# A change to a kernel

A Trainium2 kernel in raw Bass. Each change is traced through the code before it is run; then its result is given, and at the end why.

## The inputs

From the reference program:

~~~python
kernel_name = 'mk_gnn_resnorm_d1_gnn_r64_e632d4'
_drawn_inputs = setup_inputs
def setup_inputs(seed: int=0):
    np.random.seed(seed)
    _w = jnp.asarray
    def _rec_inputs():
        import jax
        import jax.numpy as jnp
        _gk = jax.random.key(seed)
        x = -0.000202 + 1 * jax.random.normal(jax.random.fold_in(_gk, 1), (100000, 64), jnp.float32)
        src = jax.random.randint(jax.random.fold_in(_gk, 2), (50000,), 0, 100000, jnp.int32)
        dst = jnp.minimum((100000 * jax.random.uniform(jax.random.fold_in(_gk, 3), (50000,)) ** 2.0).astype(jnp.int32), 99999)
        _o = jnp.argsort(dst, stable=True)
        src = src[_o]
        dst = dst[_o]
        edge_attr_32 = 0.000189758 + 1.00013 * jax.random.normal(jax.random.fold_in(_gk, 12), (50000, 32), jnp.float32)
        return (x, src, dst, edge_attr_32)
    x, src, dst, edge_attr_32 = _rec_inputs()
    def _L0_gnn_setup():
        import jax, jax.numpy as jnp
        import numpy as np
        N = 100000
        E = 25000
        ENC_EDGE = 32
        ENC_NODE = 64
        HIDDEN = 128
        key = jax.random.key(seed)
        ks = jax.random.split(key, 8)
        x = jax.random.normal(ks[0], (N, ENC_NODE), dtype=jnp.float32)
        edge_index = jax.random.randint(ks[1], (2, E), 0, N, dtype=jnp.int64)
        edge_attr = jax.random.normal(ks[2], (E, ENC_EDGE), dtype=jnp.float32)
        u = jax.random.normal(ks[3], (256, ENC_NODE), dtype=jnp.float32)
        batch = jax.random.randint(ks[4], (N,), 0, 256, dtype=jnp.int64)
        in1 = ENC_EDGE + ENC_NODE
        lim1 = float(np.sqrt(6.0 / (in1 + HIDDEN)))
        W1 = jax.random.uniform(ks[5], (in1, HIDDEN), minval=-lim1, maxval=lim1, dtype=jnp.float32)
        b1 = jnp.full((HIDDEN,), 0.01, dtype=jnp.float32)
        in2 = HIDDEN + ENC_NODE
        lim2 = float(np.sqrt(6.0 / (in2 + ENC_NODE)))
        W2 = jax.random.uniform(ks[6], (in2, ENC_NODE), minval=-lim2, maxval=lim2, dtype=jnp.float32)
        b2 = jnp.full((ENC_NODE,), 0.01, dtype=jnp.float32)
        return {'x': x, 'edge_index': edge_index, 'edge_attr': edge_attr, 'u': u, 'batch': batch, 'W1': W1, 'b1': b1, 'W2': W2, 'b2': b2}
    _L0_gnn_all = _L0_gnn_setup()
    _L0_gnn_in = {k: v for k, v in _L0_gnn_all.items() if k in ('u', 'W1', 'b1', 'W2', 'b2')}
    del _L0_gnn_all
    return {'x': x, 'src': src, 'dst': dst, 'edge_attr_32': edge_attr_32, 'L0_gnn_u': _L0_gnn_in['u'], 'L0_gnn_W1': _L0_gnn_in['W1'], 'L0_gnn_b1': _L0_gnn_in['b1'], 'L0_gnn_W2': _L0_gnn_in['W2'], 'L0_gnn_b2': _L0_gnn_in['b2']}
def setup_inputs(seed=0):
    import zlib
    import numpy as np
    out = dict(_drawn_inputs(seed))
    spreads = {'L0_gnn_b1': (0.009999999776482582, 0.2), 'L0_gnn_b2': (0.009999999776482582, 0.2)}
    factors = {}
    for name, (base, spread) in spreads.items():
        noise = np.random.default_rng([zlib.crc32(name.encode()), seed]).standard_normal(out[name].shape)
        drawn = base * np.exp(spread * noise) if base else spread * noise
        out[name] = jnp.asarray(drawn.astype(out[name].dtype))
    for name, factor in factors.items():
        out[name] = (out[name] * factor).astype(out[name].dtype)
    return out
~~~

## The kernel

This version passes the check below. Parts that the changes do not touch are left out, as marked.

~~~python
import numpy as np
import concourse.bass as bass
from concourse import mybir
from contextlib import ExitStack
N, C = 100000, 64
E, CE = 50000, 32
H = 128
P = 128
F = C + CE + 1
CB = 4
BATCHES = 98
CHUNKS = BATCHES * CB
# ... lines 13 to 15 left out
A = 2
GN = A * P
G = 4
BN = G * GN
BLOCKS = -(-N // BN)
PAIRS = BLOCKS // 2
STEP = 2 * G + 2
LAG = 2
AHEAD = 2.125
LOW = BLOCKS * GN
HIGH = G - 1
LOW_ROUND = PAIRS // 2
HIGH_CHUNK = (LOW_ROUND + 1) * 2 * CB
SLOTS = 3 + 2 * HIGH
TAKEN = (3, 2, 2, 2)
SLOT = (0, 3, 5, 7)
LOOP_FROM = (5, 2, 2, 2)
CUT = LOW + (HIGH * (BLOCKS - 1) + 1) * GN
CUT_PARTS = (N - CUT) // A
FAR = float(1 << 20)
# ... lines 36 to 38 left out
def gnn_residual_layernorm(nc, x, src, dst, edge_attr, W1, b1, W2, b2, out, scratch):
    f32, bf16, i32 = mybir.dt.float32, mybir.dt.bfloat16, mybir.dt.int32
    ALU, ACT, AX = mybir.AluOpType, mybir.ActivationFunctionType, mybir.AxisListType
    ctx = ExitStack()
    with ctx:
# ... lines 44 to 47 left out
        def sem(name):
            return ctx.enter_context(nc.semaphore(name))
        def sem2(name):
            return [sem(f"{name}{h}") for h in range(2)]
        ident = sb("ident", [P, P])
        ones = sb("ones", [P, P])
        ones_bf = sb("ones_bf", [65, P], bf16)
# ... lines 55 to 63 left out
        wz = sb("wz", [F, C])
        wx = sb("wx", [P, P])
        wsum = sb("wsum", [P, 4])
        b2rows = sb("b2rows", [65, 1, C], bf16)
        least = sb("least", [P, 4])
        most = sb("most", [P, 4])
# ... lines 70 to 72 left out
        far_first = sb("far_first", [P, G])
        last = sb("last", [P, G])
# ... lines 75 to 97 left out
        z_window = [sb(f"z_window{h}", [P, SLOTS, 3 * C], bf16) for h in range(2)]
        z_further = sb("z_further", [P, 2, 3 * C], bf16)
        square = sb("square", [P, G * A, C], bf16)
        y_sb = [sb(f"y_sb{h}", [P, G * A, C]) for h in range(2)]
        sumsq = sb("sumsq", [P, 2, G * A])
        std = sb("std", [P, 2, G * A])
        rstd = sb("rstd", [P, 2, G * A])
# ... lines 105 to 110 stand in the diff
        below, holds = (buf[:, 0:CHUNKS] for buf in x_t)
        chunk_up, chunk_down = (
            buf[:, 0:8, :].rearrange("p s q -> p (s q)").bitcast(f32)[:, 0:CHUNKS] for buf in z_window)
        score, least_row, most_row = (
            onehot[n // 2][:, 4 * (n % 2):4 * (n % 2) + 4].rearrange("p s a q -> p (s a q)").bitcast(f32)[:, 0:CHUNKS]
            for n in range(3))
        w1aug, w1aug_t, w2_agg, b2c, b2r, b2part = (
# ... lines 118 to 123 stand in the diff
        ps_x = [ps(f"ps_x{h}", [P, 512]) for h in range(2)]
        ps_z = ps("ps_z", [P, 2 * CB * C])
        z_rest = ps("z_rest", [P, 2 * CB * C])[:, :].rearrange("p (k c) -> p k c", c=C)
        ps_y = [ps(f"ps_y{h}", [P, 512]) for h in range(2)]
        ps_a, ps_b = ps_y
        s_const = sem("consts_made")
        s_index_clear = sem("index_buffers_cleared")
        s_clear = sem("buffers_cleared")
        s_ident = sem("ident_step")
        s_wload = sem("weights_loaded")
        s_srcload = sem("src_loaded")
        s_dstload = sem("dst_loaded")
        s_w = sem("weight_step_pe")
        s_dve = sem("dve_step")
        s_ckf = sem("indices_as_float")
        s_idx_t = sem("indices_transposed")
        s_idx = sem("index_tables_ready")
        s_diag = sem("diag_ready")
        s_rows = sem("bound_rows_done")
        s_bound = sem("bounds_ready")
        s_steps = sem("steps_ready")
        s_stored_steps = sem("steps_stored")
        s_loaded_steps = sem("steps_loaded")
        s_wready = sem("weights_ready")
        s_first_diag = sem("first_diag_ready")
# ... lines 149 to 154 stand in the diff
        feat_ready = sem2("feat_t_ready")
        z_done = sem2("z_in_psum")
        z_high = sem("z_high_part")
        z_left = sem("z_rest_ready")
        z_mid = sem("z_middle_part")
        z_kept = sem("z_kept")
        x_loaded = sem2("x_loaded")
        x_used = sem2("x_transposed")
        x_ready = sem2("x_t_ready")
        hots_used = sem2("onehots_used")
        hot_ready = sem("onehot_ready")
        window_ready = sem("z_window_ready")
        window2_ready = sem("z_window_of_further_chunks_ready")
# ... lines 168 to 174 stand in the diff
        s_units_t = sem("units_transposed")
        s_lacking = sem("lacking_ready")
        out_ready = sem2("out_ready")
        yout_free = sem2("yout_free")
        out_stored = sem2("out_stored")
# ... lines 180 to 183 left out
        def read_units(kind, k):
            row = units_row[0:1, k - 1:k + 1] if isinstance(k, int) else units_row[0:1, bass.ds(k - 1, 2)]
            _, (done, now) = nc.values_load_multi_w_load_instructions(
                row, engines=[kind], min_val=0, max_val=PAIRS,
                skip_runtime_bounds_check_because="the table is made within these bounds")
            return done, now
        def run_units(eng, done, now, unit):
            with eng.If(now > done):
                at = eng.alloc_register(None)
# ... lines 193 to 199 left out
        def low_part(t, b):
            at = (BLOCKS - 1 - b) * GN
            return t[at:at + GN, :].rearrange("(p a) c -> p (a c)", p=P, a=A)
        def high_part(t, b):
            at = LOW + (BLOCKS - 1 - b) * HIGH * GN
# ... lines 205 to 212 left out
        def chunk_at(k):
            at = k % 2 * (2 * CB * LOW_ROUND + CB) + (2 * CB * LOW_ROUND - CB * k)
            if isinstance(k, int):
                return at
            return nc.s_assert_within(at, 0, CHUNKS - 2 * CB, skip_runtime_bounds_check_because="rounds end with the last")
# ... lines 218 to 222 left out
        def _(sp):
            sp.wait_ge(s_index_clear, 2)
            rows = CHUNKS - CB - 3 * P
            for ck, ap, loaded in ((src_ck, src, s_srcload), (dst_ck, dst, s_dstload)):
                sp.dma_start(ck[:, 0:3, :], ap[0:3 * P * P].rearrange("(t p f) -> p t f", t=3, p=P)).then_inc(loaded, 16)
                sp.dma_start(ck[0:rows, 3, :], ap[3 * P * P:LAST_EDGES + TWICE].rearrange("(p f) -> p f", p=rows)).then_inc(loaded, 16)
                if ap is src:
                    sp.dma_start(src_ck[rows:rows + CB - 1, 3, :], src[LAST_EDGES:E].rearrange("(p f) -> p f", f=P)).then_inc(loaded, 16)
# ... lines 231 to 235 left out
            sp.dma_start(w1aug[0:C + CE, :], W1[:, :]).then_inc(s_wload, 16)
            sp.dma_start(w1aug[C + CE:F, :], b1.rearrange("(o f) -> o f", o=1)).then_inc(s_wload, 16)
            sp.dma_start(w2_agg[:, :], W2[C:C + H, :]).then_inc(s_wload, 16)
            for r in range(A):
                sp.dma_start(wx[r * C:(r + 1) * C, r * C:(r + 1) * C], W2[0:C, :]).then_inc(s_wload, 16)
            for r in range(3):
                sp.dma_start(b2c[32 * r:32 * r + 1, :], b2.rearrange("(o f) -> o f", o=1)).then_inc(s_wload, 16)
# ... lines 243 to 260 left out
            def free_yout(k, h):
                if k > 0:
                    sp.wait_ge(out_stored[h], 16 * transfers(k, h))
                sp.sem_inc(yout_free[h])
# ... lines 265 to 274 left out
            for h in range(2):
                sp.sem_inc(yout_free[h])
            for k in range(1, PAIRS + 1):
                for h in range(2):
                    if k < PAIRS:
                        load_x(k, h)
                    else:
                        sp.wait_ge(x_used[h], PAIRS)
                        sp.sem_inc(x_loaded[h], 32)
# ... lines 284 to 295 left out
        def _(pool):
            nc.gpsimd.memset(src_ck[:, :, :], 0).then_inc(s_index_clear, 1)
            nc.gpsimd.memset(dst_ck[:, :, :], -1).then_inc(s_index_clear, 1)
            nc.gpsimd.memset(wx[:, :], 0.0).then_inc(s_clear, 1)
            nc.gpsimd.memset(b2c[:, :], 0.0).then_inc(s_clear, 1)
# ... lines 301 to 304 left out
            nc.gpsimd.memset(ident[:, :], 0.0).then_inc(s_ident, 1)
            pool.wait_ge(s_ident, 1)
            nc.gpsimd.affine_select(out=ident[:, :], in_=ident[:, :], compare_op=ALU.not_equal, fill=1.0,
                                    base=0, pattern=[[-1, P]], channel_multiplier=1).then_inc(s_const, 1)
            nc.gpsimd.memset(ones[:, :], 1.0).then_inc(s_const, 1)
            nc.gpsimd.memset(ones_bf[:, :], 1.0).then_inc(s_const, 1)
            nc.gpsimd.memset(b2rows[:, :, :], 0.0).then_inc(s_const, 1)
            nc.gpsimd.memset(eps[:, :], EPS).then_inc(s_const, 1)
            nc.gpsimd.iota(node_of_col[:, :, :], pattern=[[1, A], [A, P]], base=0, channel_multiplier=0,
                           allow_small_or_imprecise_dtypes=True).then_inc(s_const, 1)
            bases = group_base[:, :].rearrange("p (b g) -> p b g", g=G)
            top, top_high = (BLOCKS - 1) * GN, LOW + (BLOCKS - 1) * HIGH * GN
            nc.gpsimd.iota(bases[:, :, 0:1], pattern=[[-GN, BLOCKS], [0, 1]], base=top, channel_multiplier=0,
                           allow_small_or_imprecise_dtypes=True).then_inc(s_const, 1)
            nc.gpsimd.iota(bases[:, :, 1:G], pattern=[[-HIGH * GN, BLOCKS], [GN, HIGH]], base=top_high, channel_multiplier=0,
                           allow_small_or_imprecise_dtypes=True).then_inc(s_const, 1)
            nc.gpsimd.iota(block_base[:, 0:1], pattern=[[0, 1]], base=top, channel_multiplier=-GN,
                           allow_small_or_imprecise_dtypes=True).then_inc(s_const, 1)
            nc.gpsimd.iota(block_base[:, 1:G], pattern=[[GN, HIGH]], base=top_high, channel_multiplier=-HIGH * GN,
                           allow_small_or_imprecise_dtypes=True).then_inc(s_const, 1)
            nc.gpsimd.iota(chunk_up, pattern=[[1, CHUNKS]], base=1, channel_multiplier=0,
                           allow_small_or_imprecise_dtypes=True).then_inc(s_const, 1)
            nc.gpsimd.iota(chunk_down, pattern=[[-1, CHUNKS]], base=512, channel_multiplier=0,
                           allow_small_or_imprecise_dtypes=True).then_inc(s_const, 1)
            nc.gpsimd.iota(chunk_of_row[:, :, :], pattern=[[P, 4], [-1, 3]], base=0, channel_multiplier=1,
                           allow_small_or_imprecise_dtypes=True).then_inc(s_const, 1)
            nc.gpsimd.iota(round_chunks[:, :], pattern=[[1, PAIRS]], base=0, channel_multiplier=0,
                           allow_small_or_imprecise_dtypes=True).then_inc(s_const, 1)
            nc.gpsimd.iota(round_no[:, :], pattern=[[0, 1]], base=-1, channel_multiplier=1,
                           allow_small_or_imprecise_dtypes=True).then_inc(s_const, 1)
            nc.gpsimd.iota(blocks_left[:, :], pattern=[[0, 1]], base=BLOCKS, channel_multiplier=-1,
                           allow_small_or_imprecise_dtypes=True).then_inc(s_const, 1)
            nc.gpsimd.iota(odd_unit[:, :], pattern=[[0, 1]], base=2, channel_multiplier=1,
                           allow_small_or_imprecise_dtypes=True).then_inc(s_const, 1)
            pool.wait_ge(s_idx, 1)
            def gather(k, h):
                wait_rounds(pool, gathered[h], k, 16 * CB)
                if k >= 2:
                    pool.wait_ge(feat_used[h], k - 1)
                for c in range(CB):
                    col = chunk_at(k) + h * CB + c
                    nc.gpsimd.indirect_dma_start(
                        out=feat[h][:, feat_at(k) + c, 0:C], out_offset=None, in_=x[:, :],
                        in_offset=bass.IndirectOffsetOnAxis(ap=src_idx[:, col:col + 1], axis=0)).then_inc(gathered[h], 16)
# ... lines 349 to 352 left out
        def _(pe):
# ... lines 354 to 357 left out
            for s in range(2):
                pe.sem_inc(hotx_used[s])
                pe.sem_inc(hots_used[s])
                pe.sem_inc(y_done[s])
            def turn(k, h, half=None):
                half = k % 2 if half is None else half
                pe.wait_ge(gathered[h], 16 * CB * (k + 1))
                pe.wait_ge(ea_loaded[h], 16 * (k + 1))
                wait_rounds(pe, feat_ready[h], k)
                for c in range(CB):
                    tr = nc.tensor.transpose(ps_t[h][0:F, c * P:(c + 1) * P], feat[h][:, half * CB + c, :], ident[:, :])
                tr.then_inc(feat_used[h], 1)
            def message(k, h):
                pe.wait_ge(feat_ready[h], k + 1)
                wait_rounds(pe, z_left, k)
                for c in range(CB):
                    mm = nc.tensor.matmul(ps_z[:, (h * CB + c) * C:(h * CB + c + 1) * C], feat_t[h][:, c * P:(c + 1) * P], wz[:, :],
                                          start=True, stop=True)
                mm.then_inc(z_done[h], 1)
            def edge_round(k):
                if isinstance(k, int):
                    turn(k, 0)
                    turn(k, 1)
                else:
                    for half in range(2):
                        with pe.If(k % 2 > 0 if half else k % 2 < 1):
                            for h in range(2):
                                turn(k, h, half=half)
                for h in range(2):
                    message(k - 1, h)
            pe.wait_ge(s_const, 1)
            pe.wait_ge(s_ckf, 1)
            for t in range(4):
                tr = nc.tensor.transpose(ps_t[0][:, t * P:(t + 1) * P], src_ckf[:, t, :], ident[:, :])
            tr.then_inc(s_idx_t, 1)
            pe.wait_ge(s_ckf, 2)
            for t in range(4):
                tr = nc.tensor.transpose(ps_t[1][:, t * P:(t + 1) * P], dst_ckf[:, t, :], ident[:, :])
# ... lines 396 to 415 stand in the diff
            mm.then_inc(s_first_rows, 1)
            pe.wait_ge(s_lacking, 1)
            nc.tensor.transpose(ps_a[0:PAIRS, 0:P], lacking[:, :], ident[:, :]).then_inc(s_units_t, 1)
            def turn_x(k, h):
                pe.wait_ge(x_loaded[h], 16 * transfers(k + 1, h))
                wait_rounds(pe, x_ready[h], k)
                for g in range(G):
                    tr = nc.tensor.transpose(ps_x[h][:, g * P:(g + 1) * P], xin[h][:, g, :], ident[:, :])
                tr.then_inc(x_used[h], 1)
            def block_sum(k, h):
# ... lines 426 to 444 stand in the diff
                    slots_sum(g, TAKEN[g])
                with pe.If(further > 0):
                    with pe.If(further > looped):
# ... lines 448 to 451 left out
                        done = pe.snap(pairs_done)
                        for s in range(2):
                            pe.wait_ge(hotx_ready[s], done)
# ... lines 455 to 461 stand in the diff
                        _, pairs = load_steps(mybir.EngineType.PE, b, G + 2, G, CHUNKS // 2)
                        for g in range(G):
                            with pe.If(pairs[g] > 0):
                                with pe.Fori(0, pairs[g]) as n:
                                    nc.tensor.reg_add(pairs_done, pairs_done, 1)
                                    done = pe.snap(pairs_done)
                                    chunk = nc.s_assert_within(
                                        pe.snap(firsts[g] + 2 * n), 0, CHUNKS - 2 - LOOP_FROM[g],
                                        skip_runtime_bounds_check_because="the table of steps ends every range before the last chunk")
                                    for s in range(2):
                                        pe.wait_ge(hotx_ready[s], done)
                                        for a in range(A):
# ... lines 474 to 480 stand in the diff
                for g in range(1, G - 1):
                    dense(g)
                dense(G - 1).then_inc(y_done[h], 1)
                turn_x(k + 1, h)
            def unit(u):
                for h in range(2):
# ... lines 487 to 492 stand in the diff
                    mm = nc.tensor.matmul(bank[:, 0:BLOCKS * groups], dst_ckf[:, t, :], picks[:, s, t, 0:BLOCKS * groups],
                                          start=(t == 0), stop=(t == 3))
                mm.then_inc(s_picked, 1)
            edge_round(LAG + 1)
# ... lines 497 to 502 stand in the diff
                for_units(pe, mybir.EngineType.PE, k - LAG, unit)
            edge_round(PAIRS - 1)
            for_units(pe, mybir.EngineType.PE, PAIRS - 1 - LAG, unit)
# ... lines 506 to 510 left out
        def _(act):
            def keep_feat(k, h):
                act.wait_ge(feat_used[h], k + 1)
                wait_rounds(act, z_done[h], k)
                nc.scalar.activation(feat_t[h][:, :], ps_t[h][0:F, :], ACT.Copy).then_inc(feat_ready[h], 1)
            def load_ea(k, h):
                if isinstance(k, int):
                    b = chunk_at(k) // CB + h
                    batch, chunks = (ea_batches[b], CB) if b < BATCHES - 1 else (ea_last, CB - 1)
                else:
                    b = k % 2 * (2 * LOW_ROUND + 1) + (2 * LOW_ROUND + h - k)
                    b = nc.s_assert_within(b, 0, BATCHES - 2, skip_runtime_bounds_check_because="rounds end with the last")
                    batch, chunks = ea_batches[b], CB
                act.dma_start(feat[h][:, bass.ds(feat_at(k), chunks), C:C + CE], batch).then_inc(ea_loaded[h], 16)
            def z_highs(k):
                for h in range(2):
                    act.wait_ge(z_done[h], k + 1)
                nc.scalar.activation(z[:, bass.ds(chunk_at(k), 2 * CB), 0, :],
                                     ps_z[:, :].rearrange("p (k c) -> p k c", c=C), ACT.Copy).then_inc(z_high, 1)
            def z_mids(k):
                act.wait_ge(z_left, k + 1)
                nc.scalar.activation(z[:, bass.ds(chunk_at(k), 2 * CB), 1, :], z_rest, ACT.Copy).then_inc(z_mid, 1)
            def keep_x(u, h):
                act.wait_ge(x_used[h], u + 1)
                nc.scalar.activation(x_t[h][:, :], ps_x[h][:, :], ACT.Copy).then_inc(x_ready[h], 1)
            def keep_y(u, h):
                act.wait_ge(y_done[h], u + 2)
                act.wait_ge(squared[h], u + 1)
                act.wait_ge(squared[1 - h], u + 1 + h)
                act.wait_ge(s_root, u + 1)
                for q in range(G * A):
                    sq = nc.scalar.activation(square[:, q, :], ps_y[h][:, q * C:(q + 1) * C], ACT.Square,
                                              accum_out=sumsq[:, h, q:q + 1])
# ... lines 544 to 549 stand in the diff
                    act.wait_ge(squared[h], u + 2)
                act.wait_ge(s_rstd, u + 2)
                nc.scalar.activation(std[:, :, :], sumsq[:, :, :], ACT.Sqrt, bias=eps[:, :], scale=1.0 / C).then_inc(s_root, 1)
            def unit(u):
                keep_y(u, 0)
                keep_x(u + 1, 0)
                keep_y(u, 1)
                root(u)
# ... lines 558 to 564 stand in the diff
                load_ea(0, h)
            act.wait_ge(s_const, 17)
            nc.scalar.activation(std_eps[:, :], eps[:, :], ACT.Sqrt)
            for h in range(2):
                keep_feat(0, h)
                load_ea(1, h)
            def edge_round(k):
                for h in range(2):
                    keep_feat(k, h)
                    load_ea(k + 1, h)
                z_highs(k - 1)
            edge_round(1)
            for k in range(2, LAG + 1):
                edge_round(k)
                z_mids(k - 2)
            edge_round(LAG + 1)
# ... lines 581 to 586 stand in the diff
                z_mids(k - 2)
                for_units(act, mybir.EngineType.Activation, k - LAG, unit)
            for h in range(2):
                keep_feat(PAIRS - 1, h)
# ... lines 591 to 600 left out
        def _(dve):
            done = [0]
            def link(ins):
                done[0] += 1
                ins.then_inc(s_dve, 1)
                dve.wait_ge(s_dve, done[0])
            pairs_done = dve.alloc_register("pairs_done_dve")
            nc.vector.reg_mov(pairs_done, 0)
            dve.sem_inc(s_rstd)
            dve.wait_ge(s_srcload, 16 * 3)
            nc.vector.tensor_copy(src_ckf[:, :, :], src_ck[:, :, :]).then_inc(s_ckf, 1)
            dve.wait_ge(s_dstload, 16 * 4)
# ... lines 613 to 658 stand in the diff
                    z_rests(0)
# ... lines 660 to 669 stand in the diff
            link(nc.vector.scalar_tensor_tensor(out=first[:, :], in0=first[:, :], scalar=float(CHUNKS - 2),
                                                in1=need[:, :], op0=ALU.min, op1=ALU.mult))
            link(nc.vector.tensor_scalar(need[:, :], far_first[:, :], 0.0, float(2 * CB * LOW_ROUND), ALU.is_le, ALU.mult))
            link(nc.vector.tensor_tensor(first[:, :], first[:, :], need[:, :], ALU.add))
            link(nc.vector.tensor_copy(steps[:, 0:G], first[:, :]))
# ... lines 675 to 680 stand in the diff
            link(nc.vector.tensor_scalar(first_round_i[:, :], steps[:, 0:G], 3, None, ALU.arith_shift_right))
            link(nc.vector.tensor_copy(first_round[:, :], first_round_i[:, :]))
            link(nc.vector.tensor_scalar(need[:, :], first_round[:, :], -2.0, float(2 * LOW_ROUND + 1), ALU.mult, ALU.add))
            link(nc.vector.scalar_tensor_tensor(out=need[:, :], in0=first[:, :], scalar=float(HIGH_CHUNK),
# ... lines 685 to 692 left out
            nc.vector.tensor_scalar(lacking[:, :], round_chunks[:, :], block_need[:, :], blocks_left[:, :],
                                    ALU.is_lt, ALU.mult).then_inc(s_lacking, 1)
# ... lines 695 to 697 left out
            link(nc.vector.tensor_scalar(extra[:, :], extra[:, :], 0.0, None, ALU.max))
            link(nc.vector.tensor_copy(steps[:, G + 2:STEP], extra[:, :]))
            link(nc.vector.tensor_scalar(steps[:, G + 2:STEP], steps[:, G + 2:STEP], 1, None, ALU.arith_shift_right))
            link(nc.vector.tensor_copy(pairs_f[:, :], steps[:, G + 2:STEP]))
# ... lines 702 to 707 stand in the diff
            link(nc.vector.scalar_tensor_tensor(out=open_block[:, :], in0=round_no[:, :], scalar=AHEAD,
                                                in1=open_block[:, :], op0=ALU.mult, op1=ALU.min))
            link(nc.vector.tensor_copy(units[:, :], open_block[:, :]))
            link(nc.vector.tensor_scalar(units[:, :], units[:, :], 1, None, ALU.arith_shift_right))
            nc.vector.memset(units_row[:, 0:2], 0)
            nc.vector.memset(units_row[:, PAIRS:PAIRS + 1], PAIRS).then_inc(s_steps, 1)
            dve.wait_ge(s_first_rows, 1)
            for s, groups in enumerate((G, G, 1)):
# ... lines 716 to 722 stand in the diff
                    link(nc.vector.tensor_tensor(b2r[:, :], b2c[:, :], b2part[:, n, :], ALU.subtract))
                    link(nc.vector.tensor_copy(b2c[:, :], b2r[:, :]))
            for n in range(3):
                nc.vector.tensor_copy(b2rows[32 * n:32 * n + 1, 0, :], b2part[32 * n:32 * n + 1, n, :])
            bases = group_base[:, :].rearrange("p (b g o) -> p b g o", g=G, o=1)
            for s, bank in enumerate((ps_x[1], ps_b)):
# ... lines 729 to 732 left out
                nc.vector.tensor_tensor(
                    dst_in_group[:, :, TAKEN[0]:SLOTS, :].rearrange("p b (g s) d -> p b g s d", s=2)[:, :, :, s, :],
                    picked[:, :, 1:G, :].to_broadcast([P, BLOCKS, HIGH, 2]),
                    bases[:, :, 1:G, :].to_broadcast([P, BLOCKS, HIGH, 2]), ALU.subtract)
            dve.wait_ge(s_picked, 3)
            ins = nc.vector.tensor_tensor(dst_in_group[:, :, 2:3, :],
                                          ps_x[0][:, 0:BLOCKS].rearrange("p (b g o) -> p b g o", g=1, o=1).to_broadcast([P, BLOCKS, 1, 2]),
# ... lines 740 to 750 stand in the diff
                firsts = [nc.s_assert_within(f, 0, CHUNKS - (5 if g == 0 else 2), skip_runtime_bounds_check_because="so the table is made")
                          for g, f in enumerate(firsts)]
                dve.wait_ge(hots_used[h], k + 1)
# ... lines 754 to 764 left out
                with dve.If(further > 0):
                    with dve.If(further > looped):
# ... lines 767 to 769 left out
                        for s in range(2):
                            dve.wait_ge(hotx_used[s], turn_no)
                            nc.vector.tensor_scalar(onehot_x[s][:, :, :], node_of_col[:, :, :], base,
                                                    dst_of[:, bass.ds(firsts[0] + (TAKEN[0] + s), 1)],
                                                    ALU.add, ALU.is_equal).then_inc(hotx_ready[s], 1)
                        nc.vector.tensor_copy(z_further[:, :, :], z[:, bass.ds(firsts[0] + TAKEN[0], 2), :, :]
                                              .rearrange("p s q c -> p s (q c)")).then_inc(window2_ready, 1)
                    with dve.If(looped > 0):
                        _, pairs = load_steps(mybir.EngineType.DVE, b, G + 2, G, CHUNKS // 2)
                        for g in range(G):
                            base = group_base[:, bass.ds(b * G + g, 1)]
                            with dve.If(pairs[g] > 0):
                                with dve.Fori(0, pairs[g]) as n:
                                    nc.vector.reg_add(pairs_done, pairs_done, 1)
                                    turn_no = dve.snap(pairs_done)
                                    chunk = nc.s_assert_within(dve.snap(firsts[g] + 2 * n), 0, CHUNKS - 2 - LOOP_FROM[g], skip_runtime_bounds_check_because="the table of steps ends every range before the last chunk")
                                    for s in range(2):
                                        dve.wait_ge(hotx_used[s], turn_no)
                                        nc.vector.tensor_scalar(onehot_x[s][:, :, :], node_of_col[:, :, :], base,
                                                                dst_of[:, bass.ds(chunk + (LOOP_FROM[g] + s), 1)],
                                                                ALU.add, ALU.is_equal).then_inc(hotx_ready[s], 1)
            def normalize(u):
                dve.wait_ge(s_root, u + 1)
                nc.vector.reciprocal(rstd[:, :, :], std[:, :, :]).then_inc(s_rstd, 1)
# ... lines 794 to 800 stand in the diff
            def unit(u):
# ... lines 802 to 809 stand in the diff
                z_lows(k - 3)
                z_rests(k - 2)
                run_units(dve, *units_of_round, unit)
            with dve.Fori(LAG + 2, PAIRS + 1) as k:
# ... lines 814 to 816 left out
            dve.wait_ge(z_kept, PAIRS)
# ... lines 818 to 835 left out
~~~

## The check

Each version is built for the chip and then run in the instruction-level simulator with its race detector on. The run must end, and the outputs must be finite and agree with the reference within bounds. A version can fail by a data race, a semaphore race, a deadlock, NaN or inf, wrong values, a read of memory that it has not written, or a refusal by the build. The simulator fills memory that was never written with NaN and refuses most reads of bytes that still belong to an earlier tile.

## Change 1, to the kernel above

~~~diff
--- before.py
+++ after.py
@@ -105,6 +105,7 @@
         yout = [sb(f"yout{h}", [P, G * A, C]) for h in range(2)]
         src_ckf, dst_ckf, dst_far, diag = [
             buf[:, :, :].rearrange("p n c -> p (n c)").rearrange("p (t q) -> p t q", t=4) for buf in (*yout, *y_sb)]
+        diag_most = dst_far
         src_ck, dst_ck = (
             z[:, 12 * n:12 * (n + 1)].rearrange("p k s c -> p (k s c)").bitcast(i32)[:, 0:4 * P]
             .rearrange("p (t q) -> p t q", t=4) for n in range(2))
@@ -118,6 +119,7 @@
             z[0:rows, 120 + 2 * n:122 + 2 * n].rearrange("p k s c -> p (k s c)").bitcast(f32)[:, 0:cols]
             for n, (rows, cols) in enumerate(((F, H), (H, F), (H, C), (65, C), (65, C), (65, 3 * C // 2))))
         b2part = b2part.bitcast(bf16).rearrange("p (n c) -> p n c", n=3)
+        b2_all = ones[:, 0:C].rearrange("p (o c) -> p o c", o=1)
         picks = z[:, 60:112].rearrange("p k s c -> p (k s c)").bitcast(f32)[:, 0:12 * BLOCKS * G] \
             .rearrange("p (s t n) -> p s t n", s=3, t=4)
         ps_t = [ps(f"ps_t{h}", [P, 512]) for h in range(2)]
@@ -149,6 +151,8 @@
         s_first_rows = sem("first_rows_done")
         s_picks = sem("picks_ready")
         s_picked = sem("dst_picked")
+        s_opened = sem("y_banks_opened")
+        s_b2 = sem("b2_on_all_partitions")
         gathered = sem2("gathered")
         ea_loaded = sem2("edge_attr_loaded")
         feat_used = sem2("feat_transposed")
@@ -168,7 +172,8 @@
         hotx_ready = sem2("onehot_x_ready")
         hotx_used = sem2("onehot_x_used")
         y_done = sem2("y_in_psum")
-        y_kept = sem2("y_kept")
+        y_copied = sem2("y_copied")
+        y_kept = sem2("y_filled_with_b2")
         squared = sem2("squared")
         s_root = sem("std_ready")
         s_rstd = sem("rstd_ready")
@@ -396,20 +401,22 @@
             tr.then_inc(s_idx_t, 1)
             pe.wait_ge(s_wload, 16 * 8)
             pe.wait_ge(s_const, 17)
-            nc.tensor.transpose(ps_a[0:H, 0:F], w1aug[:, :], ident[0:F, 0:F]).then_inc(s_w, 1)
+            nc.tensor.transpose(ps_x[1][0:H, 0:F], w1aug[:, :], ident[0:F, 0:F]).then_inc(s_w, 1)
+            for n, (bank, bound) in enumerate(((ps_a, diag), (ps_b, diag_most))):
+                pe.wait_ge(s_diag, n + 1)
+                for t in range(4):
+                    mm = nc.tensor.matmul(bank[:, t * P:(t + 1) * P], ones[:, :], bound[:, t, :], start=True, stop=True)
+                mm.then_inc(s_rows, 1)
             pe.wait_ge(s_wready, 1)
             nc.tensor.matmul(ps_z[0:F, 0:C], w1aug_t[:, :], w2_agg[:, :], start=True, stop=True).then_inc(s_w, 1)
             pe.wait_ge(s_idx, 2)
-            for n, bank in ((1, ps_a), (2, ps_b)):
-                turn(0, n - 1)
-                pe.wait_ge(s_diag, n)
-                for t in range(4):
-                    mm = nc.tensor.matmul(bank[:, t * P:(t + 1) * P], ones[:, :], diag[:, t, :], start=True, stop=True)
-                mm.then_inc(s_rows, 1)
+            for h in range(2):
+                turn(0, h)
             pe.wait_ge(s_wready, 2)
-            edge_round(1)
-            for h in range(2):
-                turn(2, h)
+            for h in range(2):
+                message(0, h)
+            for h in range(2):
+                turn(1, h)
             pe.wait_ge(s_first_diag, 1)
             for g in range(G):
                 mm = nc.tensor.matmul(ps_x[0][:, g * BLOCKS:(g + 1) * BLOCKS], ones[:, :], diag[:, g, 0:BLOCKS], start=True, stop=True)
@@ -426,19 +433,16 @@
                 b = 2 * k + h
                 _, (further, looped) = load_steps(mybir.EngineType.PE, b, G, 2, G * CHUNKS // 2)
                 pe.wait_ge(y_kept[h], k + 1)
-                pe.wait_ge(squared[h], k + 1)
-                nc.tensor.matmul(ps_y[h][:, :].rearrange("p (n c) -> p n c", c=C), ones_bf[:, :], b2rows[:, :, :].to_broadcast([65, G * A, C]),
-                                 start=True, stop=False)
                 def dense(g):
                     return nc.tensor.matmul(ps_y[h][:, g * A * C:(g + 1) * A * C], x_t[h][:, g * P:(g + 1) * P],
-                                            wx[:, :], start=False, stop=(g == G - 1))
+                                            wx[:, :], start=False, stop=False, skip_group_check=True)
                 def slots_sum(g, chunks):
                     for slot in range(SLOT[g], SLOT[g] + chunks):
                         for a in range(A):
                             col = (g * A + a) * C
                             for part in range(3):
                                 nc.tensor.matmul(ps_y[h][:, col:col + C], onehot[h][:, slot, a, :],
-                                                 z_window[h][:, slot, part * C:(part + 1) * C], start=False, stop=False)
+                                                 z_window[h][:, slot, part * C:(part + 1) * C], start=False, stop=False, skip_group_check=True)
                 pe.wait_ge(hot_ready, b + 1)
                 for g in range(G):
                     pe.wait_ge(window_ready, G * b + g + 1)
@@ -455,7 +459,7 @@
                             for a in range(A):
                                 for part in range(3):
                                     mm = nc.tensor.matmul(ps_y[h][:, a * C:(a + 1) * C], onehot_x[s][:, a, :],
-                                                          z_further[:, s, part * C:(part + 1) * C], start=False, stop=False)
+                                                          z_further[:, s, part * C:(part + 1) * C], start=False, stop=False, skip_group_check=True)
                             mm.then_inc(hotx_used[s], 1)
                     with pe.If(looped > 0):
                         _, firsts = load_steps(mybir.EngineType.PE, b, 0, G, CHUNKS - 2)
@@ -474,7 +478,7 @@
                                             col = (g * A + a) * C
                                             for part in range(3):
                                                 mm = nc.tensor.matmul(ps_y[h][:, col:col + C], onehot_x[s][:, a, :],
-                                                                      z[:, chunk + (LOOP_FROM[g] + s), part, :], start=False, stop=False)
+                                                                      z[:, chunk + (LOOP_FROM[g] + s), part, :], start=False, stop=False, skip_group_check=True)
                                         mm.then_inc(hotx_used[s], 1)
                 pe.wait_ge(x_ready[h], k + 1)
                 dense(0).then_inc(hots_used[h], 1)
@@ -487,6 +491,8 @@
                     block_sum(u, h)
             for h in range(2):
                 message(1, h)
+            for h in range(2):
+                turn(2, h)
             for s, (bank, groups) in enumerate(((ps_x[1], G), (ps_b, G), (ps_x[0], 1))):
                 for t in range(4):
                     pe.wait_ge(s_picks, 4 * s + t + 1 if s < 2 else 12)
@@ -497,6 +503,9 @@
             pe.wait_ge(s_wready, 3)
             for h in range(2):
                 turn_x(0, h)
+            for h in range(2):
+                nc.tensor.matmul(ps_y[h][:, :].rearrange("p (n c) -> p n c", c=C), ones_bf[:, :], b2rows[:, :, :].to_broadcast([65, G * A, C]),
+                                 start=True, stop=True).then_inc(s_opened, 1)
             pe.wait_ge(s_loaded_steps, 32)
             with pe.Fori(LAG + 2, PAIRS - 1) as k:
                 edge_round(k)
@@ -544,6 +553,9 @@
                 sq.then_inc(squared[h], 1)
                 act.wait_ge(out_ready[h], u + 1)
                 nc.scalar.activation(y_sb[h][:, :, :], ps_y[h][:, :].rearrange("p (n c) -> p n c", c=C),
+                                     ACT.Copy).then_inc(y_copied[h], 1)
+                act.wait_ge(y_copied[h], u + 2)
+                nc.scalar.activation(ps_y[h][:, :].rearrange("p (n c) -> p n c", c=C), b2_all[:, :, :].to_broadcast([P, G * A, C]),
                                      ACT.Copy).then_inc(y_kept[h], 1)
             def root(u):
                 for h in range(2):
@@ -558,7 +570,7 @@
                 keep_x(u + 1, 1)
             act.sem_inc(s_root)
             for h in range(2):
-                act.sem_inc(y_kept[h])
+                act.sem_inc(y_copied[h])
                 act.sem_inc(squared[h])
             act.wait_ge(s_clear, 6)
             for h in range(2):
@@ -581,6 +593,11 @@
             z_mids(LAG - 1)
             for h in range(2):
                 keep_x(0, h)
+            act.wait_ge(s_opened, 2)
+            nc.scalar.activation(b2_all[:, 0, :], ps_y[0][:, 0:C], ACT.Copy).then_inc(s_b2, 1)
+            act.wait_ge(s_b2, 1)
+            for h in range(2):
+                act.sem_inc(y_kept[h])
             act.wait_ge(s_loaded_steps, 32)
             with act.Fori(LAG + 2, PAIRS - 1) as k:
                 edge_round(k)
@@ -613,46 +630,49 @@
             nc.vector.tensor_copy(dst_ckf[:, :, :], dst_ck[:, :, :]).then_inc(s_ckf, 1)
             dve.wait_ge(s_idx_t, 1)
             nc.vector.tensor_copy(src_idx[:, :], ps_t[0][:, 0:CHUNKS]).then_inc(s_idx, 1)
+            link(nc.vector.reduce_max(most[:, :], dst_ckf[:, :, :], axis=AX.X))
+            link(nc.vector.tensor_scalar(dst_far[:, :, :], dst_ckf[:, :, :], 0.0, FAR, ALU.is_lt, ALU.mult))
+            link(nc.vector.tensor_tensor(dst_far[:, :, :], dst_far[:, :, :], dst_ckf[:, :, :], ALU.add))
+            link(nc.vector.tensor_reduce(least[:, :], dst_far[:, :, :], AX.X, ALU.min))
+            dve.wait_ge(s_const, 17)
+            for bound, matrix in ((least, diag), (most, diag_most)):
+                for t in range(4):
+                    ins = nc.vector.tensor_scalar(matrix[:, t, :], ident[:, :], bound[:, t:t + 1], None, ALU.mult)
+                ins.then_inc(s_diag, 1)
             dve.wait_ge(s_idx_t, 2)
             nc.vector.tensor_copy(dst_of[:, :], ps_t[1][:, 0:CHUNKS]).then_inc(s_idx, 1)
-            dve.wait_ge(s_idx, 2)
             dve.wait_ge(s_w, 1)
-            nc.vector.tensor_copy(w1aug_t[:, :], ps_a[0:H, 0:F]).then_inc(s_wready, 1)
+            nc.vector.tensor_copy(w1aug_t[:, :], ps_x[1][0:H, 0:F]).then_inc(s_wready, 1)
+            dve.wait_ge(s_wload, 16 * 8)
+            link(nc.vector.tensor_tensor(wx[:, :], wx[:, :], ident[:, :], ALU.add))
+            link(nc.vector.reduce_sum(wsum[:, 1:2], wx[:, :], axis=AX.X))
+            link(nc.vector.tensor_scalar(wsum[:, 3:4], wsum[:, 1:2], 1.0 / C, None, ALU.mult))
+            for r in range(A):
+                part = slice(r * C, (r + 1) * C)
+                link(nc.vector.tensor_scalar(wx[part, part], wx[part, part], wsum[part, 3:4], None, ALU.subtract))
+            for n, (bank, row) in enumerate(((ps_a, least_row), (ps_b, most_row))):
+                dve.wait_ge(s_rows, n + 1)
+                link(nc.vector.tensor_copy(row[:, :], bank[:, 0:CHUNKS]))
             dve.wait_ge(s_w, 2)
-            dve.wait_ge(s_const, 17)
             link(nc.vector.tensor_copy(wz[:, :], ps_z[0:F, 0:C]))
+            link(nc.vector.reduce_sum(wsum[0:F, 0:1], wz[:, :], axis=AX.X))
+            link(nc.vector.tensor_scalar(wsum[0:F, 0:1], wsum[0:F, 0:1], 1.0 / C, None, ALU.mult))
+            nc.vector.tensor_scalar(wz[:, :], wz[:, :], wsum[0:F, 0:1], None, ALU.subtract).then_inc(s_wready, 1)
             link(nc.vector.tensor_scalar(odd_unit[:, :], odd_unit[:, :], 2, None, ALU.bitwise_and))
             link(nc.vector.tensor_copy(held_back[:, :], odd_unit[:, :]))
             link(nc.vector.tensor_scalar(held_back[:, :], held_back[:, :], 0.5, None, ALU.mult))
             link(nc.vector.scalar_tensor_tensor(out=held_back[:, :], in0=blocks_left[:, :], scalar=float(BLOCKS - 64), in1=held_back[:, :],
                                                 op0=ALU.is_le, op1=ALU.mult))
-            link(nc.vector.tensor_tensor(wx[:, :], wx[:, :], ident[:, :], ALU.add))
-            link(nc.vector.reduce_sum(wsum[0:F, 0:1], wz[:, :], axis=AX.X))
-            link(nc.vector.reduce_sum(wsum[:, 1:2], wx[:, :], axis=AX.X))
-            link(nc.vector.reduce_sum(wsum[0:65, 2:3], b2c[:, :], axis=AX.X))
-            link(nc.vector.tensor_scalar(wsum[:, 3:4], wsum[:, 1:2], 1.0 / C, None, ALU.mult))
-            link(nc.vector.tensor_scalar(wsum[0:F, 0:1], wsum[0:F, 0:1], 1.0 / C, None, ALU.mult))
-            link(nc.vector.tensor_scalar(wsum[0:65, 2:3], wsum[0:65, 2:3], 1.0 / C, None, ALU.mult))
-            link(nc.vector.tensor_scalar(wz[:, :], wz[:, :], wsum[0:F, 0:1], None, ALU.subtract))
-            for r in range(A):
-                part = slice(r * C, (r + 1) * C)
-                link(nc.vector.tensor_scalar(wx[part, part], wx[part, part], wsum[part, 3:4], None, ALU.subtract))
-            nc.vector.tensor_scalar(b2c[:, :], b2c[:, :], wsum[0:65, 2:3], None, ALU.subtract).then_inc(s_wready, 1)
-            link(nc.vector.reduce_max(most[:, :], dst_ckf[:, :, :], axis=AX.X))
-            link(nc.vector.tensor_scalar(dst_far[:, :, :], dst_ckf[:, :, :], 0.0, FAR, ALU.is_lt, ALU.mult))
-            link(nc.vector.tensor_tensor(dst_far[:, :, :], dst_far[:, :, :], dst_ckf[:, :, :], ALU.add))
-            link(nc.vector.tensor_reduce(least[:, :], dst_far[:, :, :], AX.X, ALU.min))
-            for n, (bound, bank, row) in enumerate(((least, ps_a, least_row), (most, ps_b, most_row))):
-                for t in range(4):
-                    ins = nc.vector.tensor_scalar(diag[:, t, :], ident[:, :], bound[:, t:t + 1], None, ALU.mult)
-                ins.then_inc(s_diag, 1)
-                dve.wait_ge(s_rows, n + 1)
-                link(nc.vector.tensor_copy(row[:, :], bank[:, 0:CHUNKS]))
             def z_rests(k):
                 wait_rounds(dve, z_kept, k)
                 dve.wait_ge(z_high, k + 1)
                 nc.vector.tensor_tensor(z_rest, ps_z[:, :].rearrange("p (k c) -> p k c", c=C),
                                         z[:, bass.ds(chunk_at(k), 2 * CB), 0, :], ALU.subtract).then_inc(z_left, 1)
+            def z_lows(k):
+                dve.wait_ge(z_mid, k + 1)
+                at = chunk_at(k)
+                nc.vector.tensor_tensor(z[:, bass.ds(at, 2 * CB), 2, :], z_rest,
+                                        z[:, bass.ds(at, 2 * CB), 1, :], ALU.subtract).then_inc(z_kept, 1)
             link(nc.vector.tensor_scalar(block_end[:, :], block_base[:, :], float(GN - 1), None, ALU.add))
             for g in range(G):
                 if g == G - 1:
@@ -660,10 +680,10 @@
                 link(nc.vector.tensor_scalar(below[:, :], least_row[:, :], block_end[:, g:g + 1], None, ALU.is_le))
                 link(nc.vector.scalar_tensor_tensor(out=holds[:, :], in0=most_row[:, :], scalar=block_base[:, g:g + 1],
                                                     in1=below[:, :], op0=ALU.is_ge, op1=ALU.mult))
-                link(nc.vector.tensor_tensor(score[:, :], holds[:, :], chunk_down, ALU.mult))
-                link(nc.vector.reduce_max(far_first[:, g:g + 1], score[:, :], axis=AX.X))
-                link(nc.vector.tensor_tensor(score[:, :], holds[:, :], chunk_up, ALU.mult))
-                link(nc.vector.reduce_max(last[:, g:g + 1], score[:, :], axis=AX.X))
+                link(nc.vector.tensor_tensor_reduce(out=score[:, :], in0=holds[:, :], in1=chunk_down, scale=1.0, scalar=0.0,
+                                                    op0=ALU.mult, op1=ALU.max, accum_out=far_first[:, g:g + 1]))
+                link(nc.vector.tensor_tensor_reduce(out=score[:, :], in0=holds[:, :], in1=chunk_up, scale=1.0, scalar=0.0,
+                                                    op0=ALU.mult, op1=ALU.max, accum_out=last[:, g:g + 1]))
             link(nc.vector.tensor_scalar(first[:, :], far_first[:, :], -1.0, 512.0, ALU.mult, ALU.add))
             link(nc.vector.tensor_scalar(need[:, :], far_first[:, :], 0.0, None, ALU.is_gt))
             link(nc.vector.tensor_scalar(first[:, 0:1], first[:, 0:1], float(CHUNKS - 5), None, ALU.min))
@@ -675,6 +695,7 @@
             for g in range(G):
                 ins = nc.vector.tensor_scalar(diag[:, g, :], ident[:, :], first[:, g:g + 1], None, ALU.mult)
             ins.then_inc(s_first_diag, 1)
+            z_lows(0)
             link(nc.vector.scalar_tensor_tensor(out=far_first[:, :], in0=first[:, :], scalar=2.0, in1=last[:, :],
                                                 op0=ALU.add, op1=ALU.max))
             link(nc.vector.tensor_scalar(last[:, :], last[:, :], -1.0, None, ALU.add))
@@ -702,6 +723,7 @@
             link(nc.vector.reduce_sum(far_first[:, 1:2], pairs_f[:, :], axis=AX.X))
             link(nc.vector.tensor_tensor(far_first[:, 0:1], far_first[:, 0:1], far_first[:, 1:2], ALU.add))
             nc.vector.tensor_copy(steps[:, G:G + 2], far_first[:, 0:2]).then_inc(s_steps, 1)
+            z_rests(1)
             dve.wait_ge(s_units_t, 1)
             link(nc.vector.reduce_max(open_block[:, :], ps_a[0:PAIRS, 0:P], axis=AX.X))
             link(nc.vector.tensor_scalar(open_block[:, :], open_block[:, :], -1.0, float(BLOCKS), ALU.mult, ALU.add))
@@ -716,7 +738,9 @@
                 for t in range(4):
                     nc.vector.tensor_scalar(picks[:, s, t, 0:BLOCKS * groups], ps_x[0][:, 0:BLOCKS * groups], chunk_of_row[:, t, s:s + 1],
                                             None, ALU.is_equal).then_inc(s_picks, 1)
-            dve.wait_ge(s_wready, 2)
+            link(nc.vector.reduce_sum(wsum[0:65, 2:3], b2c[:, :], axis=AX.X))
+            link(nc.vector.tensor_scalar(wsum[0:65, 2:3], wsum[0:65, 2:3], 1.0 / C, None, ALU.mult))
+            link(nc.vector.tensor_scalar(b2c[:, :], b2c[:, :], wsum[0:65, 2:3], None, ALU.subtract))
             for n in range(3):
                 link(nc.vector.tensor_copy(b2part[:, n, :], b2c[:, :]))
                 if n < 2:
@@ -740,11 +764,6 @@
                                           bases[:, :, 0:1, :].to_broadcast([P, BLOCKS, 1, 2]), ALU.subtract)
             ins.then_inc(s_wready, 1)
             dve.wait_ge(s_wready, 3)
-            def z_lows(k):
-                dve.wait_ge(z_mid, k + 1)
-                at = chunk_at(k)
-                nc.vector.tensor_tensor(z[:, bass.ds(at, 2 * CB), 2, :], z_rest,
-                                        z[:, bass.ds(at, 2 * CB), 1, :], ALU.subtract).then_inc(z_kept, 1)
             def one_hots(k, h):
                 b = 2 * k + h
                 _, (*firsts, further, looped) = load_steps(mybir.EngineType.DVE, b, 0, G + 2, G * CHUNKS // 2)
@@ -794,7 +813,7 @@
                 dve.wait_ge(s_rstd, u + 2)
                 for h in range(2):
                     dve.wait_ge(yout_free[h], u + 1)
-                    dve.wait_ge(y_kept[h], u + 1)
+                    dve.wait_ge(y_copied[h], u + 1)
                     nc.vector.tensor_tensor(yout[h][:, :, :], y_sb[h][:, :, :],
                                             rstd[:, h, :].rearrange("p (n o) -> p n o", o=1).to_broadcast([P, G * A, C]),
                                             ALU.mult).then_inc(out_ready[h], 1)
@@ -802,8 +821,6 @@
                 one_hots(u, 0)
                 one_hots(u, 1)
                 normalize(u)
-            z_lows(0)
-            z_rests(1)
             dve.wait_ge(s_loaded_steps, 32)
             def dve_round(k):
                 units_of_round = read_units(mybir.EngineType.DVE, k - LAG)
~~~

### Trace

1. The hunks in order:
 - Name `diag_most = dst_far` (y_sb[0]).
 - Name `b2_all`, the first 64 columns of `ones`.
 - Semaphores `s_opened`, `s_b2`; `y_copied` is added and `y_kept` now means "bank filled with b2".
 - PE prologue: w1aug transposes into ps_x[1]; bound matmuls move before the wz product; `edge_round(1)` and `turn(2, h)` are replaced by turn(0), message(0), turn(1).
 - PE block_sum: the b2 matmul and the `squared` wait go; all matmuls become start=False with skip_group_check.
 - PE: `turn(2, h)` moves after `message(1, h)`; two opening matmuls on ps_y follow turn_x(0).
 - ACT: keep_y copies, then refills ps_y from b2_all; the initial increment moves to y_copied; a block after keep_x(0) reads ps_y[0] into b2_all and increments y_kept.
 - DVE: bounds move early, weight work is split, z_lows is defined early, tensor_tensor_reduce replaces multiply plus max, `z_lows(0)` follows s_first_diag, `z_rests(1)` follows s_steps, b2c centring moves, normalize waits on y_copied.

2. Is diag_most overwritten while dst_far is still needed? dst_far is consumed by `link(nc.vector.tensor_reduce(least...))`, and link waits for s_dve before the next instruction. Both matrices are then written with s_diag 1 and 2. diag is rewritten for first_diag only after DVE waited s_rows 2, so PE has read both. This closes.

3. PSUM in the prologue. The w1aug transpose is in ps_x[1], read by DVE after s_w 1. ps_a and ps_b take bound rows, read after s_rows 1 and 2. ps_z[0:F, 0:C] is written once s_wready reaches 1 and read after s_w 2; message(0) waits for s_wready 2, incremented after wz is centred. turn(0, h) writes ps_t[h] only after s_idx 2, by which time both index tables were copied out. No unordered pair appears here.

4. Does the accumulation onto an ACT-written bank hold? The opening matmul has start=True over all 512 columns and 128 partitions, so every has_written bit of the bank is set. The Trainium skill's page on PSUM states that ScalarE writes neither set nor clear the bits, and that a matmul without first_mm adds where the bit is set. Each ps_y is one whole bank, and no later start=True touches it in the printed code. The b2 seed is therefore added to.

5. Who wrote b2_all before its first read? ACT waits `s_opened, 2`, copies ps_y[0][:, 0:C] into it, waits s_b2 1, then increments y_kept. PE's printed readers of `ones`, the last being the first_rows matmuls, precede the opening matmuls in PE order, and MATMULs complete in program order. PE's block_sum(0, h) waits `y_kept[h], 1`. The counts: y_copied is 1 initially and 2 after keep_y(0), matching `u + 2`; y_kept is 1 initially and 2 after keep_y(0), which block_sum(1) requires. The removed `squared` wait is covered because the refill follows the squares and the copy on ACT's strict FIFO, with a wait on the copy. The b2rows writes sit behind s_wready 3, which PE waits for before opening.

6. Edge-round counts at the start, with LAG = 2. ACT runs keep_feat(0), edge_round(1), then for k = 2 the printed adjacent lines `edge_round(k)` and `z_mids(k - 2)`. So before z_mids(0) ACT must complete:
 - keep_feat(2, h): `act.wait_ge(feat_used[h], 3)` and z_done[h] at 2;
 - z_highs(1): `act.wait_ge(z_done[h], k + 1)` with k = 1, thus z_done 2.
 feat_used 3 is given by PE's turn(2, h); z_done 2 is given by message(1, h).

7. Where are these on PE now? The order is turn(0), message(0), turn(1), wait `s_first_diag, 1`, first_rows matmuls, `pe.wait_ge(s_lacking, 1)`, the lacking transpose, then definitions, then message(1, h), then turn(2, h). Both increments ACT needs therefore lie behind s_lacking 1.

8. What precedes s_lacking on DVE? After `ins.then_inc(s_first_diag, 1)` the new line is `z_lows(0)`, whose first act is `dve.wait_ge(z_mid, 1)`. The only printed increment of z_mid is in z_mids, and z_mids(0) gives the first. The instruction `nc.vector.tensor_scalar(lacking...)...then_inc(s_lacking, 1)` comes later in the DVE stream.

9. Could something break this circle? As a question: can message(1) run without s_lacking? No, it is the same PE stream, program order, and the wait is printed unconditionally. Can z_mids(0) run with feat_used at 2? No, keep_feat(2, 0) is ahead of it in ACT's stream. Might an omitted initial increment of z_mid or feat_used help? keep_feat(k) waits k + 1 with turn(k) giving the (k + 1)th, and z_lows(k) likewise matches z_mids(k), so a lead would break those pairings; the printed code has none.

10. State at the stop. DVE has done z_rests(0), z_left = 1, and waits for z_mid 1 with z_mid 0. PE has feat_used = 2 on both halves, z_done = 1, and waits for s_lacking 1 with 0. ACT has finished edge_round(1), z_high = 1, and waits for feat_used[0] ≥ 3. The previous order did not do this: z_lows(0) came after all of the table work, and turn(2) came before first_diag, leaving the lacking instruction free of z_mid.

11. The added z_rests(1) needs z_kept 1 and z_high 2, and is after s_lacking; it lies beyond the same blocked point. It feeds message(2).

12. Remaining places. tensor_tensor_reduce works on SBUF operands with fp32 values below 2^24 and a [P, 1] accumulator; ones_bf and b2rows are as before. The y_sb[0] and y_sb[1] contents that normalize(0) reads are finite diagonal values. wx is altered only after s_wload 128, and PE uses it much later. chunk_at(0) = 192 and chunk_at(1) = 384, so the early z writes at 192:200 and 384:392 miss picks at 60:112 and the weight aliases from 120. Nothing fails before the circle.

13. Forecast: the seeding of PSUM by ACT looks sound, but the circle DVE (z_mid) → ACT (feat_used, z_done) → PE (s_lacking) → DVE holds on every schedule and is reached in the prologue. The run should stop in a deadlock.

Verdict before the run: it deadlocks (chance of passing: 4 in 100).

### Result

The version failed with a data race.

~~~text
RaceCondition: Single-core race (core 0)
READ(yout1) without proper synchronization with prior op WRITE(yout1) which is DVE instruction #2, but this READ is only synchronized with DVE instructions through #1.
Prior Instruction I-7683 : DVE TensorCopy wait:S[dst_loaded]>=64 out=[dt.float32@yout1_set:[[512, 128], [1, 512]]] in=[dt.int32@z_set+1152:[[37632, 128], [1, 512]]]  update:S[indices_as_float]++1
Current Instruction I-7686 : DVE TensorReduce out=[dt.float32@most_set:[[4, 128], [1, 4]]] in=[dt.float32@yout1_set:[[512, 128], [128, 4], [1, 128]]] op=AluOpType.max axis=AxisListType.X  update:S[dve_step]++1
~~~

## Trying a fix

The read is the moved `reduce_max(most...)` on `dst_ckf`, which lies in yout1. The write is the copy from `dst_ck`, DVE instruction #2. DVE next waits only for `s_idx_t` 1, which PE reaches from `s_ckf` 1, so only instruction #1 is known complete. Previously `s_idx_t` 2 carried the second copy's completion; the change placed the reduction ahead of it. A direct wait for `s_ckf` 2 supplies this and keeps the reduction early. Behind it stands the circle of steps 6 to 9: `z_lows(0)` precedes `s_lacking`, while `message(1, h)` and `turn(2, h)` follow PE's wait for it. They must stand before that wait, but after `s_first_diag`; moving them keeps `z_lows(0)` early.

~~~diff
--- before.py
+++ after.py
@@ -422,4 +422,8 @@
                 mm = nc.tensor.matmul(ps_x[0][:, g * BLOCKS:(g + 1) * BLOCKS], ones[:, :], diag[:, g, 0:BLOCKS], start=True, stop=True)
             mm.then_inc(s_first_rows, 1)
+            for h in range(2):
+                message(1, h)
+            for h in range(2):
+                turn(2, h)
             pe.wait_ge(s_lacking, 1)
             nc.tensor.transpose(ps_a[0:PAIRS, 0:P], lacking[:, :], ident[:, :]).then_inc(s_units_t, 1)
@@ -490,8 +494,4 @@
                 for h in range(2):
                     block_sum(u, h)
-            for h in range(2):
-                message(1, h)
-            for h in range(2):
-                turn(2, h)
             for s, (bank, groups) in enumerate(((ps_x[1], G), (ps_b, G), (ps_x[0], 1))):
                 for t in range(4):
@@ -631,4 +631,5 @@
             dve.wait_ge(s_idx_t, 1)
             nc.vector.tensor_copy(src_idx[:, :], ps_t[0][:, 0:CHUNKS]).then_inc(s_idx, 1)
+            dve.wait_ge(s_ckf, 2)
             link(nc.vector.reduce_max(most[:, :], dst_ckf[:, :, :], axis=AX.X))
             link(nc.vector.tensor_scalar(dst_far[:, :, :], dst_ckf[:, :, :], 0.0, FAR, ALU.is_lt, ALU.mult))
~~~

The new wait counts both conversion copies, so the reduction is ordered after its producer. `z_rests(0)` precedes `s_first_diag`, so `message(1, h)` finds `z_left` at 1. Then `turn(2, h)` brings `feat_used` to 3, ACT finishes `z_mids(0)`, and DVE passes `z_lows(0)` to `s_lacking`. All counts stay unchanged. The remaining risks are a left-out wait or alias and the untested refill of PSUM by ACT; the printed orders support both. Chance of passing: 77 in 100.

The patched version passed the check.

The run passes with both parts together. It confirms the wait and the new PE order as a pair, but not the circle, since no run had the wait alone, and nothing was run on a chip.

Both parts cure: the wait adds only the missing edge, and the move keeps `z_lows(0)` early, but places `message(1, h)` and `turn(2, h)` ahead of the lacking transpose.

"They must stand before that wait, but after `s_first_diag`" is too strong on both counts. `z_lows(0)` could instead move below `s_lacking`. By the printed calls, `message(1, h)` needs only `feat_ready` 2 and `z_left` 1, and `z_rests(0)` does not wait for `s_first_diag`; the definition of `wait_rounds` is among the left-out lines.

## Why change 1 failed

The deciding rule comes from the message: program order on DVE does not count as synchronization, so a read of what DVE wrote needs an explicit drain or a wait that implies its producer has completed, through the producer's increment or that of a later compute instruction on the same engine. `link` waits after its instruction and does not guard the read inside it. Before the change, `dve.wait_ge(s_idx_t, 2)` above the reduce protected it, because PE gives that increment after `pe.wait_ge(s_ckf, 2)`.

On a chip, the Trainium skill's VectorE page says a same-engine read-after-write is unsafe without a semaphore, but that one intervening DVE op removed the stale reads it measured. The `src_idx` copy intervenes here, so harm is unlikely; this pair was not run.

The trace in hindsight. Step 2 went wrong. It asked who overwrites `diag_most` and quoted `tensor_reduce(least...)`, but never asked who orders the first read in the moved block, `reduce_max(most[:, :], dst_ckf[:, :, :], ...)`. Step 12's "Nothing fails before the circle" is therefore false. Step 13's "The run should stop in a deadlock" is false as well: the run stopped at the race.

The circle in steps 6 to 10 recounts correctly from the printed lines. It is a likely second fault, not shown by a run, since the race is reported first and the patched version removes both. There `message(1, h)` and `turn(2, h)` stand before `pe.wait_ge(s_lacking, 1)`, so ACT reaches `z_mids(0)` without it.

To carry over. When a block is moved above a wait on its own engine, find the producer of every operand the block reads and check that a remaining wait implies that producer's completion, by its own increment or, for a compute producer, that of a later compute instruction on its engine (or, for a producer on the same engine, that an explicit drain stands between), even when the producer is on the same VectorE queue. Keep checking the prologue from the start after a deadlock is found further on.
